# A change to a kernel

A Trainium2 kernel in raw Bass. Each change is traced through the code before it is run; then its result is given, and at the end why.

## The inputs

From the reference program:

~~~python
kernel_name = 'mk_vit_tower_d1_tok_img1024_r4_246456'
~~~

The reference program's inputs, by name, type and shape:

~~~text
x: float32 [64, 96, 96, 3]
L0_tok_W_proj: float32 [256, 768]
L0_tok_b_proj: float32 [256]
L0_tok_pos_emb: float32 [36, 256]
L0_attn_Wq: float32 [256, 1024]
L0_attn_Wk: float32 [256, 1024]
L0_attn_Wv: float32 [256, 1024]
L0_attn_Wb: float32 [256, 8]
L0_attn_Wa: float32 [256, 8]
L0_attn_Wo: float32 [1024, 256]
L0_attn_ln1_w: float32 [256]
L0_attn_ln1_b: float32 [256]
L0_attn_ln2_w: float32 [256]
L0_attn_ln2_b: float32 [256]
L0_attn_W1: float32 [256, 1024]
L0_attn_b1: float32 [1024]
L0_attn_W2: float32 [1024, 256]
L0_attn_b2: float32 [256]
L0_ffn_norm_w: float32 [256]
L0_ffn_router_w: float32 [256, 8]
L0_ffn_w1: float32 [8, 256, 512]
L0_ffn_w3: float32 [8, 256, 512]
L0_ffn_w2: float32 [8, 512, 256]
~~~

## The kernel

This version passes the check below. Parts that the changes do not touch are left out, as marked.

~~~python
from contextlib import ExitStack
import concourse.bass as bass
from concourse import mybir
ALU = mybir.AluOpType
ACT = mybir.ActivationFunctionType
F32 = mybir.dt.float32
F16 = mybir.dt.float16
U32 = mybir.dt.uint32
AX_X = mybir.AxisListType.X
IMAGES = 64
SEQ = 36
D = 256
PATCH = 768
H, DK = 8, 128
F = 1024
E, FE = 8, 512
UNIT_IMAGES = 8
UNITS = IMAGES // UNIT_IMAGES
UT = UNIT_IMAGES * SEQ
TPU = 3
TT = UT // TPU
TILES = UNITS * TPU
KD = D // 128
KP = PATCH // 128
BATCH_IMAGES = 128 // H
BATCHES = IMAGES // BATCH_IMAGES
GROUPS = [(0, 3), (3, 3), (6, 2)]
EPS = 1e-5
LOOPS = 2
L2_EPS = 1e-6
WS = 64.0
OS = 16.0
QS = 256.0
ONE = 1
# ... lines 35 to 41 stand in the diff
    "weights0": "loaded0 loaded1 hi_done lo_done consts made".split(),
    "weights1": "loaded0 loaded1 hi_done lo_done consts made".split(),
}
for _r in range(1, LOOPS + 1):
    SEMAPHORES[f"moe{_r}"] = """sq_act sum_ready root_ready zn_ready zt_ready zt_hi zt_lo logit_ready shifted exp_ready
        order picked counted spread_ready spread_used places_ready gathered0 gathered1 gathered2 gathered3 xt_ready xt_hi
        xt_lo up1_ready up3_ready silu_ready g_ready gt_ready gt_hi gt_lo y_ready y_taken scattered0 scattered1 back0 back1
        used base_ready out_stored stored0 stored1""".split()
class Chain:
    def __init__(self, engine, sem, per_turn=0):
        self.engine, self.sem, self.per_turn, self.n = engine, sem, per_turn, 0
        self.base = 0
    def turn(self, base):
        self.base, self.n = base, 0
    def link(self, ins):
# ... lines 57 to 62 stand in the diff
    return [(hi_a, hi_b), (lo_a, hi_b), (hi_a, lo_b)]
def load_weights(nc, ctx, m, jobs):
    with ExitStack() as own:
        stage = [own.enter_context(nc.sbuf_tensor(f"w{m.round}_stage{i}", [128, 2048], F32)) for i in range(2)]
        loaded0, loaded1, hi_done, lo_done, consts, made = m.sems[f"weights{m.round}"]
        loaded = [loaded0, loaded1]
        pieces = []
        for src, hi, lo, n in jobs:
            for a in range(0, n, 2048):
                b = min(n, a + 2048)
                pieces.append((src[:, a:b], hi[:, a:b], lo[:, a:b], b - a))
        block = own.enter_context(nc.Block())
        @block.sync
        def _(sp):
            for t, (src, _, _, n) in enumerate(pieces):
                if t >= 2:
                    sp.wait_ge(lo_done, t - 1)
                sp.dma_start(stage[t % 2][:, 0:n], src).then_inc(loaded[t % 2], 16)
            if m.first:
                for phase, names in SEMAPHORES.items():
                    for name, s in zip(names, m.sems[phase]):
                        if not phase.startswith("weights") and not name.startswith(DMA_SEMAPHORES):
                            sp.sem_inc(s, ONE)
# ... lines 86 to 89 left out
        def _(act):
            for t, (_, hi, _, n) in enumerate(pieces):
                act.wait_ge(loaded[t % 2], 16 * (t // 2 + 1))
                nc.scalar.activation(hi, stage[t % 2][:, 0:n], ACT.Copy, scale=WS).then_inc(hi_done, 1)
        @block.vector
        def _(dve):
            for t, (_, hi, lo, n) in enumerate(pieces):
                dve.wait_ge(hi_done, t + 1)
                nc.vector.scalar_tensor_tensor(lo, stage[t % 2][:, 0:n], WS, hi, ALU.mult, ALU.subtract).then_inc(lo_done, 1)
# ... lines 99 to 103 left out
        else:
            @block.gpsimd
            def _(pool):
                nc.gpsimd.memset(m.ident[:], 0.0).then_inc(made, 1)
                nc.gpsimd.memset(m.head_ones[:], 0.0).then_inc(made, 1)
                nc.gpsimd.memset(m.minus_half[:], -0.5).then_inc(made, 1)
                pool.wait_ge(made, 3)
                nc.gpsimd.affine_select(out=m.ident[:], in_=m.ident[:], compare_op=ALU.not_equal, fill=1.0,
                                        base=0, pattern=[[-1, 128]], channel_multiplier=1).then_inc(made, 1)
                nc.gpsimd.affine_select(out=m.head_ones[:], in_=m.head_ones[:], compare_op=ALU.not_equal, fill=1.0,
                                        base=0, pattern=[[-1, H], [1, H]], channel_multiplier=0).then_inc(made, 1)
# ... lines 115 to 121 left out
def route_constants(nc, pool, m, made):
# ... lines 123 to 127 left out
    nc.gpsimd.iota(m.expert_no[:], [[1, E]], base=0, channel_multiplier=0, **exact).then_inc(made, 1)
    nc.gpsimd.iota(m.by128[:], [[128, IMAGES * SEQ // 128]], base=0, channel_multiplier=0, **exact).then_inc(made, 1)
    nc.gpsimd.iota(m.tile_no[:], [[1, SLOT_TILES]], base=0, channel_multiplier=0, **exact).then_inc(made, 1)
    nc.gpsimd.iota(m.row_no[:], [[1, 128]], base=0, channel_multiplier=0, **exact).then_inc(made, 1)
    nc.gpsimd.iota(m.name_of[:], [[1, 2], [2 * TT, TILES]], base=1, channel_multiplier=2, **exact).then_inc(made, 1)
    nc.gpsimd.iota(m.spare_row[:], [[128, SLOT_TILES]], base=2 * IMAGES * SEQ, channel_multiplier=1, **exact).then_inc(made, 1)
    pool.wait_ge(made, 10)
    nc.gpsimd.affine_select(out=m.earlier[:], in_=m.earlier[:], compare_op=ALU.is_gt, fill=0.0, base=0,
                            pattern=[[1, TT]], channel_multiplier=-1).then_inc(made, 1)
    nc.gpsimd.affine_select(out=m.not_first[:], in_=m.not_first[:], compare_op=ALU.is_gt, fill=0.0, base=0,
                            pattern=[[0, E], [1, TILES]], channel_multiplier=0).then_inc(made, 1)
    pool.wait_ge(made, 12)
def normalise(nc, dve, chain, m, src, dst, turn, k):
    nc.vector.memset(m.carry[:], 0.0)
    for j in range(TPU):
        ins = nc.vector.bn_stats(m.stats[:, j, :], src(j))
    chain.link(ins)
    nc.vector.memset(m.carry[:], 0.0)
    for j in range(TPU):
        ins = nc.vector.bn_aggr(m.mv[:, j, :], m.stats[:, j, :])
    chain.link(ins)
    nc.vector.tensor_scalar(m.vareps[:], m.mv[:, :, 1], EPS, None, ALU.add).then_inc(m.var_ready, 1)
    dve.wait_ge(m.root_ready, ONE + turn * m.roots_per_turn + k)
    for j in range(TPU):
        ins = nc.vector.tensor_scalar(dst(j), src(j), m.mv[:, j, 0:1], m.rstd[:, j:j + 1], ALU.subtract, ALU.mult)
    chain.link(ins)
def roots(nc, pool, m, turns, per_turn):
    with nc.gpsimd.Fori(0, turns) as u:
        for k in range(per_turn):
            pool.wait_ge(m.var_ready, ONE + u * per_turn + (k + 1))
            nc.gpsimd.tensor_tensor(m.rstd[0:TT, :], m.vareps[0:TT, :], m.minus_half[0:TT, 0:TPU],
                                    ALU.pow).then_inc(m.root_ready, 1)
def phase_tokens(nc, m):
    with ExitStack() as own:
        def sb(name, shape, dt):
            return own.enter_context(nc.sbuf_tensor(f"t{m.round}_" + name, shape, dt))
        (x_loaded, x_hi, x_lo, tok_ready, tok_taken, m.var_ready, m.root_ready, n_ready, nt_ready, nt_hi, nt_lo,
         order) = m.sems["tokens"]
# ... lines 166 to 170 left out
        LINKS = 8
# ... lines 172 to 174 left out
        def _(sp):
            sp.dma_start(xin[:], m.x[0]).then_inc(x_loaded, 16)
            with nc.sync.Fori(1, UNITS) as u:
# ... lines 178 to 182 left out
        def _(act):
# ... lines 184 to 191 left out
            with nc.scalar.Fori(0, UNITS - 1) as u:
# ... lines 193 to 199 left out
        def _(pe):
# ... lines 201 to 221 left out
            with nc.tensor.Fori(0, UNITS - 1) as u:
# ... lines 223 to 226 left out
        def _(dve):
            chain = Chain(dve, order)
            def split_x(u):
                dve.wait_ge(x_hi, ONE + u + 1)
                dve.wait_ge(tok_ready, ONE + u)
                nc.vector.tensor_tensor(xl[:], xin[:], xh[:], ALU.subtract).then_inc(x_lo, 1)
            def norms(u):
                chain.turn(ONE + u * LINKS)
                dve.wait_ge(tok_ready, ONE + u + 1)
                nc.vector.scalar_tensor_tensor(m.h[:, u, :], tok_ps, 1.0 / WS, m.pos[:], ALU.mult, ALU.add).then_inc(tok_taken, 1)
                dve.wait_ge(tok_taken, ONE + u + 1)
                hv = lambda j: m.h[:, u, j * D:(j + 1) * D]
                nv = lambda j: m.n1[:, u, j * D:(j + 1) * D]
                chain.link(nc.vector.tensor_tensor(m.h[:, u, :], m.h[:, u, :], m.bproj[:], ALU.add))
                normalise(nc, dve, chain, m, hv, nv, u, 1)
                dve.wait_ge(nt_ready, ONE + u)
                normalise(nc, dve, chain, m, nv, lambda j: n_tok[:, j, :], u, 2)
                for j in range(TPU):
                    ins = nc.vector.tensor_tensor(n_tok[:, j, :], n_tok[:, j, :], m.ln1_w[:], ALU.mult)
                chain.link(ins)
                for j in range(TPU):
                    ins = nc.vector.tensor_tensor(n_tok[:, j, :], n_tok[:, j, :], m.ln1_b[:], ALU.add)
                ins.then_inc(n_ready, 1)
                assert chain.n == LINKS, chain.n
            def split_nt(u):
                dve.wait_ge(nt_hi, ONE + u + 1)
                nc.vector.tensor_tensor(m.nt_lo[:, u, :, :], nt_ps, m.nt_hi[:, u, :, :], ALU.subtract).then_inc(nt_lo, 1)
            split_x(0)
            with nc.vector.Fori(0, UNITS - 1) as u:
                split_x(u + 1)
                norms(u)
                split_nt(u)
            norms(UNITS - 1)
# ... lines 260 to 266 stand in the diff
            return own.enter_context(nc.sbuf_tensor("g_" + name, shape, dt))
        qks = [sb(f"qks{p}", [128, 2, UT], F32) for p in range(2)]
        sq = [sb(f"sq{p}", [128, UT], F32) for p in range(2)]
        gsb = [sb(f"gsb{p}", [128, 4, UNIT_IMAGES // 2, 2 * SEQ], F32) for p in range(2)]
        qn_sb = sb("qn_sb", [H, UT], F32)
        ba_sb = sb("ba_sb", [2 * H, UT], F32)
        gram = sb("gram", [128, SEQ, 2 * SEQ], F32)
        gate = sb("gate", [128, 2, SEQ], F32)
        qn, norm2, rk = sb("qn", [128, SEQ], F32), sb("norm2", [128, 2, SEQ], F32), sb("rk", [128, 2, SEQ], F32)
        beta_k = sb("beta_k", [128, SEQ], F32)
        pool_carry = sb("pool_carry", [128, 1], F32)
# ... lines 278 to 289 stand in the diff
            def project(u, h):
                p = h % 2
                pe.wait_ge(qk_act, ONE + u * H + max(h - 1, 0))
                for c, (whi, wlo) in enumerate([(m.wq_hi, m.wq_lo), (m.wk_hi, m.wk_lo)]):
                    terms = [t for k in range(KD) for t in passes(
                        whi[:, k * H * DK + h * DK:k * H * DK + (h + 1) * DK],
                        wlo[:, k * H * DK + h * DK:k * H * DK + (h + 1) * DK],
                        m.nt_hi[:, u, k, :], m.nt_lo[:, u, k, :])]
                    for i, (a, b) in enumerate(terms):
                        last = nc.tensor.matmul(m.ps[:, 2 * p + c, 0:UT], a, b, start=(i == 0), stop=(i == len(terms) - 1))
                last.then_inc(qk_ready, 1)
            def products(u, h):
                p = h % 2
                qh, ql = m.qk_hi[p], m.qk_lo[p]
                pe.wait_ge(qk_hi, ONE + u * H + h + 1)
                pe.wait_ge(qk_lo, ONE + u * H + h + 1)
                pe.wait_ge(gram_taken, ONE + u * H + max(h - 1, 0))
                for i in range(UNIT_IMAGES):
                    out = m.ps[64 * (i % 2):64 * (i % 2) + 64, 4 + p, (i // 2) * 72:(i // 2) * 72 + 72]
                    k0 = UT + i * SEQ
                    kh, kl = qh[:, k0:k0 + 64], ql[:, k0:k0 + 64]
                    rh = qh[:, 0:2 * UT].rearrange("p (c t) -> p c t", c=2)[:, :, i * SEQ:(i + 1) * SEQ]
                    rl = ql[:, 0:2 * UT].rearrange("p (c t) -> p c t", c=2)[:, :, i * SEQ:(i + 1) * SEQ]
                    for n, (a, b) in enumerate(passes(kh, kl, rh, rl)):
                        last = nc.tensor.matmul(out, a, b, start=(n == 0), stop=(n == 2))
                last.then_inc(gram_ready, 1)
                pe.wait_ge(sq_ready, ONE + u * H + h + 1)
                nc.tensor.matmul(m.ps[0:H, 6, 0:UT], m.head_ones[:, h, :], sq[p][:], start=(h == 0),
                                 stop=(h == H - 1)).then_inc(sq_used, 1)
            with nc.tensor.Fori(0, UNITS) as u:
# ... lines 320 to 322 left out
                    m.nt_hi[:, u, k, :], m.nt_lo[:, u, k, :])]
                for i, (a, b) in enumerate(terms):
                    last = nc.tensor.matmul(m.ps[0:2 * H, 7, 0:UT], a, b, start=(i == 0), stop=(i == len(terms) - 1))
                last.then_inc(small_ready, 1)
                project(u, 0)
                for h in range(1, H):
                    project(u, h)
                    products(u, h - 1)
                products(u, H - 1)
        @block.scalar
        def _(act):
            def take(u, h, first):
                if h % 4 == 0 and not first:
                    act.wait_ge(stored[h // 4], u * 128)
                act.wait_ge(gram_ready, ONE + u * H + h + 1)
                nc.scalar.activation(gsb[h // 4][:, h % 4, :, :].rearrange("p c n -> p (c n)"),
                                     m.ps[:, 4 + h % 2, 0:PAIRS * 72], ACT.Copy).then_inc(gram_taken, 1)
            def unit(u, first):
                act.wait_ge(small_ready, ONE + u + 1)
                if not first:
                    act.wait_ge(small_stored, u * 48)
                nc.scalar.activation(ba_sb[:], m.ps[0:2 * H, 7, 0:UT], ACT.Sigmoid, scale=1.0 / WS).then_inc(small_taken, 1)
                for h in range(H):
# ... lines 346 to 356 stand in the diff
                act.wait_ge(sq_used, ONE + u * H + H)
                nc.scalar.activation(qn_sb[:], m.ps[0:H, 6, 0:UT], ACT.Copy).then_inc(small_taken, 1)
            unit(0, True)
            with nc.scalar.Fori(1, UNITS) as u:
# ... lines 361 to 412 stand in the diff
            flat = lambda a: a.rearrange("p s t -> p (s t)")
            def low(b, slot):
                n, h, p = b * SLOTS + slot, slot % H, slot % 2
                dve.wait_ge(qk_hi, ONE + n + 1)
                dve.wait_ge(gram_ready, ONE + b * SLOTS + (H if slot >= H else 0) + max(h - 1, 0))
                nc.vector.tensor_tensor(m.qk_lo[p][:, 0:2 * UT].rearrange("p (c t) -> p c t", c=2), qks[p][:],
                                        m.qk_hi[p][:, 0:2 * UT].rearrange("p (c t) -> p c t", c=2), ALU.subtract).then_inc(qk_lo, 1)
            def squares(b):
                chain.turn(ONE + b * LINKS)
                dve.wait_ge(loaded, 64 * b + 64)
                diag = flat(gram[:])[:, SEQ:SEQ + (SEQ - 1) * (2 * SEQ + 1) + 1:2 * SEQ + 1]
                chain.link(nc.vector.tensor_scalar(norm2[:, 0, :], diag, L2_EPS, None, ALU.add))
                nc.vector.tensor_scalar(norm2[:, 1, :], qn[:], L2_EPS, None, ALU.add).then_inc(sums, 1)
# ... lines 426 to 441 stand in the diff
            def batch(b, solve):
# ... lines 443 to 454 stand in the diff
                    finish(b - 1)
            batch(0, False)
            with nc.vector.Fori(1, BATCHES) as b:
                batch(b, True)
            squares(BATCHES - 1)
            matrices(BATCHES - 1)
            for s in range(SEQ - 1, 0, -1):
                column(s)
            finish(BATCHES - 1)
        @block.sync
        def _(sp):
            def store_small(u):
                sp.wait_ge(small_taken, ONE + 2 * u + 1)
                settle(sp, small_taken)
                for c, dst in enumerate([m.beta_d, m.alpha_d]):
                    sp.dma_start(dst[u].rearrange("i h t -> h i t"),
                                 ba_sb[c * H:(c + 1) * H, :].rearrange("h (i t) -> h i t", t=SEQ)).then_inc(small_stored, 16)
            def store_grams(u):
                for b in range(2):
                    sp.wait_ge(gram_taken, ONE + u * H + 4 * b + 4)
                    settle(sp, gram_taken)
                    for par in range(2):
                        dst = m.gram_d[u].rearrange("(c par) h s n -> par h s c n", par=2)
                        for hh in range(4):
                            sp.dma_start(dst[par, 4 * b + hh], gsb[b][64 * par:64 * par + SEQ, hh, :, :]).then_inc(stored[b], 16)
                sp.wait_ge(small_taken, ONE + 2 * u + 2)
                settle(sp, small_taken)
                sp.dma_start(m.qn_d[u].rearrange("i h t -> h i t"),
                             qn_sb[:].rearrange("h (i t) -> h i t", t=SEQ)).then_inc(small_stored, 16)
            def load_batch(b):
                sp.wait_ge(small_stored, 96 * b + 96)
                sp.wait_ge(stored[0], 256 * b + 256)
                sp.wait_ge(stored[1], 256 * b + 256)
                settle(sp, stored[1])
                sp.dma_start(gate[:, 0, :], m.beta_b[b]).then_inc(loaded, 16)
                sp.dma_start(gate[:, 1, :], m.alpha_b[b]).then_inc(loaded, 16)
                sp.dma_start(qn[:], m.qn_b[b]).then_inc(loaded, 16)
                sp.dma_start(gram[:], m.gram_b[b]).then_inc(loaded, 16)
            def store_batch(b):
                dst = m.w_b[b]
# ... lines 495 to 500 stand in the diff
                    store_grams(2 * b + v)
            store_units(0)
# ... lines 503 to 510 stand in the diff
        def sb(name, shape, dt):
            return own.enter_context(nc.sbuf_tensor(f"m{m.round}_" + name, shape, dt))
        (w_loaded, v_ready, v_act, v_hi, v_lo, o_ready, o_hi, o_lo, wo_ready, x2_taken, n_ready, nt_ready, nt_hi, nt_lo,
         a_ready, a_act, a_hi, a_lo, y_ready, y_taken, order, m.var_ready, m.root_ready) = m.sems["mix"]
        m.roots_per_turn = 2
        vs = sb("vs", [128, 2, 512], F32)
        v_h = [sb(f"v_h{g}", [128, 1024], F16) for g in range(3)]
        v_l = [sb(f"v_l{g}", [128, 1024], F16) for g in range(3)]
        ot_h, ot_l = sb("ot_h", [128, H, UT], F16), sb("ot_l", [128, H, UT], F16)
        x2 = sb("x2", [TT, TPU * D], F32)
        n_tok = sb("n_tok", [TT, TPU, D], F32)
        ht_h, ht_l = sb("ht_h", [128, KD, UT], F16), sb("ht_l", [128, KD, UT], F16)
        a_s = [sb(f"a_s{p}", [128, UT], F32) for p in range(2)]
        at_h, at_l = sb("at_h", [128, F // 128, UT], F16), sb("at_l", [128, F // 128, UT], F16)
        tok_ps = m.ps[0:TT, 4:6, :].rearrange("p b n -> p (b n)")[:, 0:TPU * D]
        nt_ps = m.ps[:, 6:8, 0:UT]
        FC = F // 128
        VH = len(GROUPS) * 2
        LINKS = 9
        block = own.enter_context(nc.Block())
        @block.sync
        def _(sp):
            with nc.sync.Fori(0, UNITS) as u:
# ... lines 534 to 543 left out
        def _(pe):
# ... lines 545 to 584 left out
            def feed(u, mixed):
# ... lines 586 to 595 left out
                for f in range(FC):
                    if f == 0:
                        pe.wait_ge(o_hi, ONE + mixed * H)
                        pe.wait_ge(o_lo, ONE + mixed * H)
# ... lines 600 to 618 left out
            with nc.tensor.Fori(0, UNITS - 1) as u:
# ... lines 620 to 626 left out
        def _(act):
            def values(u):
                for t in range(VH):
# ... lines 630 to 633 left out
                    nc.scalar.activation(vs[0:rows, half, :], m.ps[0:rows, half, :], ACT.Silu, scale=1.0 / WS).then_inc(v_act, 1)
# ... lines 635 to 638 left out
            def heads(u):
                act.wait_ge(wo_ready, ONE + u)
                for h in range(H):
                    act.wait_ge(o_ready, ONE + u * H + h + 1)
                    nc.scalar.activation(ot_h[:, h, :], m.ps[:, 2 + h % 2, 0:UT], ACT.Copy, scale=OS / QS).then_inc(o_hi, 1)
            def feed(u):
# ... lines 645 to 648 left out
                for f in range(FC):
                    act.wait_ge(a_ready, ONE + u * FC + f + 1)
                    act.wait_ge(a_lo, ONE + u * FC + max(f - 1, 0))
                    nc.scalar.activation(a_s[f % 2][:], m.ps[:, 2 + f % 2, 0:UT], ACT.Gelu, scale=1.0 / WS,
# ... lines 653 to 657 left out
            with nc.scalar.Fori(0, UNITS - 1) as u:
# ... lines 659 to 663 left out
        def _(dve):
            chain = Chain(dve, order)
            def values(u):
                for t in range(VH):
# ... lines 668 to 670 left out
                    nc.vector.tensor_tensor(v_l[g][0:rows, half * 512:half * 512 + 512], vs[0:rows, half, :],
                                            v_h[g][0:rows, half * 512:half * 512 + 512], ALU.subtract).then_inc(v_lo, 1)
            def heads(u):
                for h in range(H):
                    dve.wait_ge(o_hi, ONE + u * H + h + 1)
                    nc.vector.scalar_tensor_tensor(ot_l[:, h, :], m.ps[:, 2 + h % 2, 0:UT], OS / QS, ot_h[:, h, :],
                                                   ALU.mult, ALU.subtract).then_inc(o_lo, 1)
            def second_norm(u):
                chain.turn(ONE + u * LINKS)
                dve.wait_ge(wo_ready, ONE + u + 1)
                nc.vector.scalar_tensor_tensor(x2[:], tok_ps, 1.0 / (WS * OS), m.n1[:, u, :], ALU.mult, ALU.add).then_inc(x2_taken, 1)
                dve.wait_ge(x2_taken, ONE + u + 1)
                normalise(nc, dve, chain, m, lambda j: x2[:, j * D:(j + 1) * D], lambda j: n_tok[:, j, :], u, 1)
                for j in range(TPU):
                    ins = nc.vector.tensor_tensor(n_tok[:, j, :], n_tok[:, j, :], m.ln2_w[:], ALU.mult)
                chain.link(ins)
                for j in range(TPU):
                    ins = nc.vector.tensor_tensor(n_tok[:, j, :], n_tok[:, j, :], m.ln2_b[:], ALU.add)
                ins.then_inc(n_ready, 1)
                chain.link(nc.vector.tensor_tensor(m.h[:, u, :], m.h[:, u, :], x2[:], ALU.add))
                for j in range(TPU):
                    ins = nc.vector.tensor_tensor(m.h[:, u, j * D:(j + 1) * D], m.h[:, u, j * D:(j + 1) * D], m.b2[:], ALU.add)
                chain.link(ins)
            def feed(u):
                dve.wait_ge(nt_hi, ONE + u + 1)
                nc.vector.tensor_tensor(ht_l[:], nt_ps, ht_h[:], ALU.subtract).then_inc(nt_lo, 1)
                for f in range(FC):
                    dve.wait_ge(a_hi, ONE + u * FC + f + 1)
                    nc.vector.tensor_tensor(at_l[:, f, :], a_s[f % 2][:], at_h[:, f, :], ALU.subtract).then_inc(a_lo, 1)
                dve.wait_ge(y_ready, ONE + u + 1)
                nc.vector.scalar_tensor_tensor(m.h[:, u, :], tok_ps, 1.0 / WS, m.h[:, u, :], ALU.mult, ALU.add).then_inc(y_taken, 1)
# ... lines 702 to 704 left out
                assert chain.n == LINKS, chain.n
            values(0)
            heads(0)
            with nc.vector.Fori(0, UNITS - 1) as u:
# ... lines 709 to 718 left out
def phase_moe(nc, m, last_round):
    sems = m.sems[f"moe{m.round}"]
    with ExitStack() as own:
        def sb(name, shape, dt):
            return own.enter_context(nc.sbuf_tensor(f"e{m.round}_" + name, shape, dt))
        (sq_act, sum_ready, root_ready, zn_ready, zt_ready, zt_hi, zt_lo, logit_ready, shifted, exp_ready, order, picked, counted,
         spread_ready, spread_used, places_ready, gathered0, gathered1, gathered2, gathered3, xt_ready, xt_hi, xt_lo,
         up1_ready, up3_ready, silu_ready, g_ready, gt_ready, gt_hi, gt_lo, y_ready, y_taken, scattered0, scattered1,
         back0, back1, used, base_ready, out_stored, stored0, stored1) = sems
        gathered, scattered, back, zn_stored = [gathered0, gathered1, gathered2, gathered3], [scattered0, scattered1], [back0, back1], [stored0, stored1]
# ... lines 729 to 736 left out
        total, inv, den = sb("total", [TT, TILES], F32), sb("inv", [TT, TILES], F32), sb("den", [TT, TILES], F32)
# ... lines 738 to 747 left out
        tiles, upto, before = sb("tiles", [TT, E], F32), sb("upto", [TT, E], F32), sb("before", [TT, E], F32)
# ... lines 749 to 774 left out
        def _(sp):
            with nc.sync.Fori(0, UNITS // 2) as i:
# ... lines 777 to 792 left out
        def _(pool):
            pool.wait_ge(sum_ready, 1 + ONE)
            nc.gpsimd.tensor_tensor(rms[:], ssv[:], m.minus_half[0:TT, 0:TILES], ALU.pow).then_inc(root_ready, 1)
# ... lines 796 to 817 left out
        def expert_loop(engine, body):
            body(0, 0, None, True, True)
            body(1, 1, None, True, True)
            with engine.Fori(1, (Q - 3) // 2) as i:
# ... lines 822 to 827 left out
        def _(pe):
# ... lines 829 to 865 left out
            def rows_over(q, buf, nth):
                pe.wait_ge(gathered[buf], nth * 16 + 16)
                pe.wait_ge(xt_hi, q + ONE)
                pe.wait_ge(xt_lo, q + ONE)
                for k in range(KD):
                    last = nc.tensor.transpose(m.ps[:, XT, k * 128:(k + 1) * 128], xs[buf][:, k * 128:(k + 1) * 128], m.ident[:])
# ... lines 872 to 918 left out
            with nc.tensor.Fori(0, (Q - 3) // 4) as i:
# ... lines 920 to 925 left out
        def _(act):
            for u in range(UNITS):
                last = nc.scalar.activation(scratch[2][:], m.n1[:, u, 2 * D:3 * D], ACT.Square, accum_out=ss[:, u * TPU + 2:u * TPU + 3])
# ... lines 929 to 940 left out
            def gated(q, p):
                act.wait_ge(up1_ready, q + (1 + ONE))
                nc.scalar.activation(si[p][:], m.ps[:, 2 * p, :], ACT.Silu, scale=1.0 / WS).then_inc(silu_ready, 1)
# ... lines 944 to 957 left out
        def _(dve):
            chain = Chain(dve, order)
            chain.turn(ONE)
            for u in range(UNITS):
                for j in range(2):
                    z = m.n1[:, u, j * D:(j + 1) * D]
                    ins = nc.vector.scalar_tensor_tensor(scratch[j][:], z, 1.0, z, ALU.mult, ALU.mult,
                                                         accum_out=ss[:, u * TPU + j:u * TPU + j + 1])
                chain.link(ins)
            dve.wait_ge(sq_act, UNITS + ONE)
            nc.vector.tensor_scalar(ssv[:], ss[:], 1.0 / D, RMS_EPS, ALU.mult, ALU.add).then_inc(sum_ready, 1)
            dve.wait_ge(root_ready, 1 + ONE)
            def normed(u):
# ... lines 971 to 974 left out
                for j in range(TPU):
                    ins = nc.vector.scalar_tensor_tensor(stage[b][:, j, :], m.n1[:, u, j * D:(j + 1) * D],
                                                         rms[:, u * TPU + j:u * TPU + j + 1], m.norm_w[:], ALU.mult, ALU.mult)
                ins.then_inc(zn_ready, 1)
            normed(0)
            for u in range(UNITS):
# ... lines 981 to 983 left out
                nc.vector.tensor_tensor(zt_l[u % 2][:], m.ps[:, 2 * (u % 2):2 * (u % 2) + 2, 0:UT], zt_h[u % 2][:], ALU.subtract).then_inc(zt_lo, 1)
            dve.wait_ge(logit_ready, UNITS + ONE)
            chain.link(nc.vector.tensor_scalar(flat(logit[:]), log_ps, 1.0 / WS, None, ALU.mult))
            for t in range(TILES):
                ins = nc.vector.max(top[:, t, :], logit[:, t, :])
            chain.link(ins)
            for t in range(TILES):
                ins = nc.vector.max_index(index[:, t, :], top[:, t, :], logit[:, t, :])
            chain.link(ins)
            chain.link(nc.vector.tensor_copy(pick[:], index[:, :, 0:2]))
            for c in range(2):
                ins = nc.vector.tensor_tensor(mask[c][:], pick[:, :, c].unsqueeze(1).to_broadcast([TT, E, TILES]),
                                              m.expert_no[:].unsqueeze(2).to_broadcast([TT, E, TILES]), ALU.is_equal)
            chain.link(ins)
            nc.vector.tensor_tensor(both[:], mask[0][:], mask[1][:], ALU.add).then_inc(picked, 1)
            nc.vector.tensor_tensor(ex[:], logit[:], top[:, :, 0:1].to_broadcast([TT, TILES, E]), ALU.subtract).then_inc(shifted, 1)
            dve.wait_ge(counted, 1 + ONE)
            chain.link(nc.vector.tensor_copy(flat(counts[:]), cnt_ps))
            chain.link(nc.vector.tensor_tensor_scan(flat(running[:]), flat(m.not_first[:]), flat(counts[:]), 0.0, ALU.mult, ALU.add))
            n_e = running[:, :, TILES - 1]
            chain.link(nc.vector.tensor_tensor(more[:], n_e.unsqueeze(2).to_broadcast([TT, E, TPE]),
                                               m.by128[:].unsqueeze(1).to_broadcast([TT, E, TPE]), ALU.is_gt))
            chain.link(nc.vector.tensor_reduce(tiles[:], more[:], AX_X, ALU.add))
            chain.link(nc.vector.tensor_tensor_scan(upto[:], m.ones_row[:], tiles[:], 0.0, ALU.mult, ALU.add))
            chain.link(nc.vector.tensor_tensor(before[:], upto[:], tiles[:], ALU.subtract))
            chain.link(nc.vector.tensor_scalar(before[:], before[:], 128.0, None, ALU.mult))
            chain.link(nc.vector.tensor_tensor(flat(place[:]), pre_ps, flat(running[:]), ALU.add))
            chain.link(nc.vector.tensor_tensor(place[:], place[:], counts[:], ALU.subtract))
            chain.link(nc.vector.tensor_tensor(place[:], place[:], before[:].unsqueeze(2).to_broadcast([TT, E, TILES]), ALU.add))
            for c in range(2):
                chain.link(nc.vector.tensor_tensor(chosen[:], mask[c][:], place[:], ALU.mult))
# ... lines 1015 to 1020 left out
            for n, (c, t0) in enumerate(STEPS):
                if n >= 2:
                    dve.wait_ge(spread_used, n - 1 + ONE)
                nc.vector.tensor_tensor(at_row[n % 2][:], m.row_no[:].unsqueeze(1).to_broadcast([TT, TC, 128]),
                                        row_f[:, c, t0:t0 + TC].unsqueeze(2).to_broadcast([TT, TC, 128]), ALU.is_equal)
                chain.link(nc.vector.tensor_tensor(at_tile[n % 2][:], m.tile_no[:].unsqueeze(1).to_broadcast([TT, TC, Q]),
                                                   tile_f[:, c, t0:t0 + TC].unsqueeze(2).to_broadcast([TT, TC, Q]), ALU.is_equal))
                nc.vector.tensor_tensor(at_tile[n % 2][:], at_tile[n % 2][:], m.name_of[:, c, t0:t0 + TC].unsqueeze(2).to_broadcast([TT, TC, Q]),
                                        ALU.mult).then_inc(spread_ready, 1)
            shape = [1, SLOT_TILES, E]
            chain.link(nc.vector.tensor_tensor(past[:], m.tile_no[0:1].unsqueeze(2).to_broadcast(shape),
                                               upto[0:1].unsqueeze(1).to_broadcast(shape), ALU.is_ge))
# ... lines 1033 to 1041 left out
            chain.link(nc.vector.tensor_tensor(empty[:], empty[:], m.spare_row[:], ALU.mult))
# ... lines 1043 to 1046 left out
            chain.link(nc.vector.reciprocal(inv[:], total[:]))
            for c in range(2):
                chain.link(nc.vector.tensor_tensor(chosen[:].rearrange("p e t -> p t e"), ex[:], mask[c][:].rearrange("p e t -> p t e"), ALU.mult))
                chain.link(nc.vector.tensor_reduce(score[:, c, :], chosen[:].rearrange("p e t -> p t e"), AX_X, ALU.add))
                chain.link(nc.vector.tensor_tensor(score[:, c, :], score[:, c, :], inv[:], ALU.mult))
            chain.link(nc.vector.scalar_tensor_tensor(den[:], score[:, 0, :], GATE_EPS, score[:, 1, :], ALU.add, ALU.add))
            chain.link(nc.vector.reciprocal(den[:], den[:]))
            for c in range(2):
                chain.link(nc.vector.tensor_tensor(gate[c][:], score[:, c, :], den[:], ALU.mult))
            def rows_in(q, p):
                dve.wait_ge(xt_hi, q + (1 + ONE))
                nc.vector.tensor_tensor(xt_l[p][:], m.ps[:, XT, 0:D], xt_h[p][:], ALU.subtract).then_inc(xt_lo, 1)
            def gated(q, p):
                dve.wait_ge(silu_ready, q + (1 + ONE))
                dve.wait_ge(up3_ready, q + (1 + ONE))
                nc.vector.scalar_tensor_tensor(g[p][:], m.ps[:, 2 * p + 1, :], 1.0 / WS, si[p][:], ALU.mult, ALU.mult).then_inc(g_ready, 1)
            def body(q, p, i, more_rows, more_up):
# ... lines 1064 to 1066 left out
                nc.vector.tensor_tensor(gt_l[:], m.ps[:, GT, :], gt_h[:], ALU.subtract).then_inc(gt_lo, 1)
# ... lines 1068 to 1072 left out
                nc.vector.tensor_scalar(ys[p][:], m.ps[:, Y, 0:D], 1.0 / WS, None, ALU.mult).then_inc(y_taken, 1)
# ... lines 1074 to 1079 left out
            for u in range(UNITS):
                dve.wait_ge(back[u % 2], 16 * (u // 2 + 1))
                for c in range(2):
                    for j in range(TPU):
                        z = total_out[:, u, j * D:(j + 1) * D]
                        ins = nc.vector.scalar_tensor_tensor(z, yb[u % 2][:, j, c, :], gate[c][:, u * TPU + j:u * TPU + j + 1], z, ALU.mult, ALU.add)
                    if c == 0:
                        chain.link(ins)
                    else:
                        ins.then_inc(used, 1)
# ... lines 1090 to 1092 left out
def build(nc, a, out):
    ctx = ExitStack()
    with ctx:
        m = Memory()
        m.out = out
        def sb(name, shape, dt):
            return ctx.enter_context(nc.sbuf_tensor(name, shape, dt))
        m.x = a["x"]
        m.round = 0
        m.sems = {k: [ctx.enter_context(nc.semaphore(f"{k}_{n}")) for n in names] for k, names in SEMAPHORES.items()}
        m.ps = ctx.enter_context(nc.psum_tensor("ps", [128, 8, 512], F32))
        m.ident, m.minus_half = sb("ident", [128, 128], F32), sb("minus_half", [128, 2 * SEQ], F32)
# ... lines 1105 to 1113 left out
        batch = "(b v) i h t -> b (v i h) t"
        m.gram_b = m.gram_d.rearrange("(b v) i h s n -> b (v i h) s n", v=2)
        m.w_b = m.w_d.rearrange("(b v) i h s n -> b (v i h) s n", v=2)
        m.beta_b, m.alpha_b, m.qn_b = (t.rearrange(batch, v=2) for t in (m.beta_d, m.alpha_d, m.qn_d))
        with ExitStack() as att:
            def sa(name, shape, dt):
                return att.enter_context(nc.sbuf_tensor(name, shape, dt))
# ... lines 1121 to 1148 left out
        with ExitStack() as moe:
            def sm(name, shape, dt):
                return moe.enter_context(nc.sbuf_tensor(name, shape, dt))
# ... lines 1152 to 1210 left out
~~~

## The check

Each version is built for the chip and then run in the instruction-level simulator with its race detector on. The run must end, and the outputs must be finite and agree with the reference within bounds. A version can fail by a data race, a semaphore race, a deadlock, NaN or inf, wrong values, a read of memory that it has not written, or a refusal by the build. The simulator fills memory that was never written with NaN and refuses most reads of bytes that still belong to an earlier tile.

## Change 1, to the kernel above

~~~diff
--- before.py
+++ after.py
@@ -35,7 +35,7 @@
 DMA_SEMAPHORES = ("gathered", "scattered", "back", "stored", "out_stored", "small_stored", "w_stored", "w_loaded", "x_loaded", "loaded")
 SEMAPHORES = {
     "grams": """qk_ready qk_act qk_hi qk_lo sq_ready sq_used gram_ready gram_taken small_ready small_taken sums inv masks
-        scaled order mixed stored0 stored1 small_stored loaded w_stored""".split(),
+        scaled order built mixed w_free stored0 stored1 small_stored loaded w_stored""".split(),
     "tokens": """x_loaded x_hi x_lo tok_ready tok_taken var_ready root_ready n_ready nt_ready nt_hi nt_lo order""".split(),
     "mix": """w_loaded v_ready v_act v_hi v_lo o_ready o_hi o_lo wo_ready x2_taken n_ready nt_ready nt_hi nt_lo
         a_ready a_act a_hi a_lo y_ready y_taken order var_ready root_ready""".split(),
@@ -57,6 +57,10 @@
         self.n += 1
         ins.then_inc(self.sem, 1)
         self.engine.wait_ge(self.sem, self.base + self.n)
+    def behind(self, ins):
+        self.n += 1
+        ins.then_inc(self.sem, 1)
+        self.engine.wait_ge(self.sem, self.base + self.n - 1)
 def settle(engine, sem):
     engine.wait_ge(sem, 0)
 def passes(hi_a, lo_a, hi_b, lo_b):
@@ -260,7 +264,7 @@
             split_nt(UNITS - 1)
 def phase_grams(nc, m):
     (qk_ready, qk_act, qk_hi, qk_lo, sq_ready, sq_used, gram_ready, gram_taken, small_ready, small_taken, sums, inv, masks,
-     scaled, order, mixed, stored0, stored1, small_stored, loaded, w_stored) = m.sems["grams"]
+     scaled, order, built, mixed, w_free, stored0, stored1, small_stored, loaded, w_stored) = m.sems["grams"]
     stored = [stored0, stored1]
     with ExitStack() as own:
         def sb(name, shape, dt):
@@ -278,12 +282,12 @@
         decay = sb("decay", [128, SEQ, SEQ], F32)
         mask_alpha, mask_beta = sb("mask_alpha", [128, SEQ, SEQ], F32), sb("mask_beta", [128, SEQ, SEQ], F32)
         at, wt = mask_alpha, mask_beta
-        prod = sb("prod", [128, SEQ * SEQ // 4], F32)
+        prod = [sb(f"prod{i}", [128, SEQ * SEQ // 8 + SEQ], F32) for i in range(2)]
         w_out = sb("w_out", [128, SEQ, 2 * SEQ], F16)
         PAIRS = UNIT_IMAGES // 2
         SLOTS = 2 * H
-        FIRST = 6
-        LINKS = 5 + 2 * (SEQ - 1)
+        LOADED, BUILD = 3, 7
+        LINKS = 4 + 4 * (SEQ - 2) + 2 + 1
         block = own.enter_context(nc.Block())
         @block.tensor
         def _(pe):
@@ -346,11 +350,12 @@
                     p = h % 2
                     act.wait_ge(qk_ready, ONE + u * H + h + 1)
                     act.wait_ge(qk_lo, ONE + u * H + max(h - 1, 0))
-                    act.wait_ge(sq_ready, ONE + u * H + max(h - 1, 0))
                     nc.scalar.activation(qks[p][:], m.ps[:, 2 * p:2 * p + 2, 0:UT], ACT.Silu, scale=1.0 / WS).then_inc(qk_act, 1)
                     act.wait_ge(qk_act, ONE + u * H + h + 1)
                     act.wait_ge(gram_ready, ONE + u * H + max(h - 1, 0))
                     nc.scalar.activation(m.qk_hi[p][:, 0:2 * UT].rearrange("p (c t) -> p c t", c=2), qks[p][:], ACT.Copy).then_inc(qk_hi, 1)
+                    act.wait_ge(sq_used, ONE + u * H + max(h - 1, 0))
+                    nc.scalar.activation(sq[p][:], qks[p][:, 0, :], ACT.Square).then_inc(sq_ready, 1)
                     if h > 0:
                         take(u, h - 1, first)
                 take(u, H - 1, first)
@@ -361,52 +366,29 @@
                 unit(u, False)
         @block.gpsimd
         def _(pool):
-            def square(b, slot):
-                n, h = b * SLOTS + slot, slot % H
-                pool.wait_ge(qk_act, ONE + n + 1)
-                pool.wait_ge(sq_used, ONE + b * SLOTS + (H if slot >= H else 0) + max(h - 1, 0))
-                nc.gpsimd.tensor_tensor(sq[h % 2][:], qks[h % 2][:, 0, :], qks[h % 2][:, 0, :], ALU.mult).then_inc(sq_ready, 1)
             def decays(b):
                 pool.wait_ge(loaded, 64 * b + 64)
+                pool.wait_ge(mixed, ONE + b)
                 nc.gpsimd.tensor_tensor(pool_carry[:], m.minus_half[:, 0:1], m.minus_half[:, 0:1], ALU.mult)
                 nc.gpsimd.affine_select(out=mask_alpha[:], in_=gate[:, 1, :].unsqueeze(1).to_broadcast([128, SEQ, SEQ]),
                                         compare_op=ALU.is_gt, fill=0.0, base=0, pattern=[[-1, SEQ], [1, SEQ]],
                                         channel_multiplier=0).then_inc(masks, 1)
-            def inverse_roots(b):
+            def inverse_root(b, c):
+                nc.gpsimd.tensor_tensor(rk[:, c, :], norm2[:, c, :], m.minus_half[:, 0:SEQ], ALU.pow).then_inc(inv, 1)
+            with nc.gpsimd.Fori(0, BATCHES) as b:
+                decays(b)
                 pool.wait_ge(sums, ONE + b + 1)
-                nc.gpsimd.tensor_tensor(rk[:].rearrange("p c t -> p (c t)"), norm2[:].rearrange("p c t -> p (c t)"),
-                                        m.minus_half[:], ALU.pow).then_inc(inv, 1)
-                pool.wait_ge(inv, ONE + 2 * b + 1)
+                inverse_root(b, 0)
+                pool.wait_ge(inv, ONE + 3 * b + 1)
                 nc.gpsimd.tensor_tensor(beta_k[:], gate[:, 0, :], rk[:, 0, :], ALU.mult).then_inc(inv, 1)
-            def starts(b):
-                pool.wait_ge(inv, ONE + 2 * b + 2)
+                pool.wait_ge(inv, ONE + 3 * b + 2)
                 nc.gpsimd.tensor_tensor(pool_carry[:], m.minus_half[:, 0:1], m.minus_half[:, 0:1], ALU.mult)
                 nc.gpsimd.affine_select(out=mask_beta[:], in_=beta_k[:].unsqueeze(2).to_broadcast([128, SEQ, SEQ]),
                                         compare_op=ALU.is_equal, fill=0.0, base=0, pattern=[[-1, SEQ], [1, SEQ]],
                                         channel_multiplier=0).then_inc(masks, 1)
-            def scale(b, c):
-                part = gram[:, :, SEQ:2 * SEQ] if c == 0 else gram[:, :, 0:SEQ]
-                nc.gpsimd.tensor_tensor(part, part, rk[:, c, :].unsqueeze(1).to_broadcast([128, SEQ, SEQ]), ALU.mult).then_inc(scaled, 1)
-            def batch(b, solve):
-                for slot in range(SLOTS):
-                    square(b, slot)
-                    if solve:
-                        if slot == FIRST - 3:
-                            decays(b - 1)
-                            inverse_roots(b - 1)
-                        if slot == FIRST - 2:
-                            starts(b - 1)
-                            scale(b - 1, 0)
-                        if slot == FIRST - 1:
-                            scale(b - 1, 1)
-            batch(0, False)
-            with nc.gpsimd.Fori(1, BATCHES) as b:
-                batch(b, True)
-            decays(BATCHES - 1)
-            inverse_roots(BATCHES - 1)
-            starts(BATCHES - 1)
-            scale(BATCHES - 1, 0)
-            scale(BATCHES - 1, 1)
+                kk = gram[:, :, SEQ:2 * SEQ]
+                nc.gpsimd.tensor_tensor(kk, kk, rk[:, 0, :].unsqueeze(1).to_broadcast([128, SEQ, SEQ]), ALU.mult).then_inc(scaled, 1)
+                inverse_root(b, 1)
         @block.vector
         def _(dve):
             chain = Chain(dve, order)
@@ -426,16 +408,27 @@
             def matrices(b):
                 dve.wait_ge(masks, ONE + 2 * b + 2)
                 chain.link(nc.vector.tensor_tensor_scan(flat(decay[:]), flat(mask_alpha[:]), flat(mask_beta[:]), 0.0, ALU.mult, ALU.add))
-                dve.wait_ge(scaled, ONE + 2 * b + 2)
+                dve.wait_ge(scaled, ONE + b + 1)
                 chain.link(nc.vector.tensor_tensor(at[:], decay[:], gram[:, :, SEQ:2 * SEQ], ALU.mult))
-                chain.link(nc.vector.tensor_tensor(wt[:], decay[:], gram[:, :, 0:SEQ], ALU.mult))
+                nc.vector.tensor_tensor(wt[:], decay[:], gram[:, :, 0:SEQ], ALU.mult).then_inc(built, 1)
+                dve.wait_ge(built, ONE + b + 1)
             def column(s):
-                n = SEQ - s
-                share = prod[:, 0:s * n].rearrange("p (c t) -> p c t", t=n)
-                chain.link(nc.vector.tensor_tensor(share, wt[:, s, s:SEQ].unsqueeze(1).to_broadcast([128, s, n]),
-                                                   at[:, 0:s, s].unsqueeze(2).to_broadcast([128, s, n]), ALU.mult))
-                chain.link(nc.vector.tensor_tensor(wt[:, 0:s, s:SEQ], wt[:, 0:s, s:SEQ], share, ALU.subtract))
+                n, far = SEQ - s, s // 2
+                parts = [(prod[0], far, s), (prod[1], 0, far)] if far else [(prod[0], 0, s)]
+                link = chain.behind if far else chain.link
+                for buf, c0, c1 in parts:
+                    share = buf[:, 0:(c1 - c0) * n].rearrange("p (c t) -> p c t", t=n)
+                    link(nc.vector.tensor_tensor(share, wt[:, s, s:SEQ].unsqueeze(1).to_broadcast([128, c1 - c0, n]),
+                                                 at[:, c0:c1, s].unsqueeze(2).to_broadcast([128, c1 - c0, n]), ALU.mult))
+                for buf, c0, c1 in parts:
+                    share = buf[:, 0:(c1 - c0) * n].rearrange("p (c t) -> p c t", t=n)
+                    link(nc.vector.tensor_tensor(wt[:, c0:c1, s:SEQ], wt[:, c0:c1, s:SEQ], share, ALU.subtract))
+                if s == 2:
+                    dve.wait_ge(order, chain.base + chain.n)
             def finish(b):
+                dve.wait_ge(inv, ONE + 3 * b + 3)
+                chain.link(nc.vector.tensor_tensor(wt[:], wt[:], rk[:, 1, :].unsqueeze(1).to_broadcast([128, SEQ, SEQ]), ALU.mult))
+                dve.wait_ge(w_free, ONE + b)
                 chain.link(nc.vector.tensor_scalar(w_out[:, :, 0:SEQ], wt[:], QS, None, ALU.mult))
                 nc.vector.scalar_tensor_tensor(w_out[:, :, SEQ:2 * SEQ], wt[:], QS, w_out[:, :, 0:SEQ], ALU.mult, ALU.subtract).then_inc(mixed, 1)
                 assert chain.n == LINKS, chain.n
@@ -443,12 +436,12 @@
                 for slot in range(SLOTS):
                     low(b, slot)
                     if solve:
-                        if slot == FIRST - 3:
+                        if slot == LOADED:
                             squares(b - 1)
-                        if slot == FIRST - 1:
+                        if slot == BUILD:
                             matrices(b - 1)
-                        if slot >= FIRST:
-                            todo, k = SLOTS - FIRST, slot - FIRST
+                        if slot >= BUILD:
+                            todo, k = SLOTS - BUILD, slot - BUILD
                             for i in range((SEQ - 1) * k // todo, (SEQ - 1) * (k + 1) // todo):
                                 column(SEQ - 1 - i)
                 if solve:
@@ -495,6 +488,7 @@
                 sp.wait_ge(mixed, ONE + b + 1)
                 sp.dma_start(dst, w_out[:]).then_inc(w_stored, 16)
                 sp.wait_ge(w_stored, 16 * b + 16)
+                sp.sem_inc(w_free, 1)
             def store_units(b):
                 for v in range(2):
                     store_small(2 * b + v)
@@ -503,8 +497,9 @@
             load_batch(0)
             with nc.sync.Fori(1, BATCHES) as b:
                 store_units(b)
+                sp.wait_ge(built, ONE + b)
+                load_batch(b)
                 store_batch(b - 1)
-                load_batch(b)
             store_batch(BATCHES - 1)
 def phase_mix(nc, m):
     with ExitStack() as own:
~~~

### Trace

1. The hunks in order.
- Semaphores: "grams" gains `built` and `w_free`.
- `Chain.behind`: increments, then waits for `n - 1`.
- Unpacking: follows the new list.
- `prod` becomes two buffers of 198 floats; `FIRST` becomes `LOADED, BUILD = 3, 7`; `LINKS` changes.
- ACT: the `sq_ready` wait goes, and a Square into `sq[p]` with a `sq_used` wait comes in.
- Pool: squares go. One loop does decays, root 0, `beta_k`, starts, the kk scaling and root 1; `inv` rises 3 per batch, `scaled` 1.
- DVE: `built`, split columns, query scaling moved to `finish`, `w_free` wait, new slots.
- SP: `sem_inc(w_free, 1)`; `load_batch(b)` goes before `store_batch(b - 1)` behind `built`.

2. Do the new semaphores start at ONE? The initial loop skips "weights" phases and names beginning with `DMA_SEMAPHORES`. Neither `built` nor `w_free` begins with any entry (`w_stored` and `w_loaded` differ), so both get 1. Names listed: 6+6+23+12+23+2·41 = 152. List and unpacking agree in order.

3. `LINKS`. squares gives 1 and matrices gives 2 (scan, `at`). Columns 35..2 give 34·4 = 136, column 1 gives 2, and `finish` gives 2. The sum is 143; the constant is 4+136+2+1 = 143. The assertion holds.

4. `prod` size. The far part needs ceil(s/2)·(36−s): s=19 gives 170, s=17 gives 171, s=15 gives 168. 198 suffices. The near part peaks at 162. Growth is 288 bytes per partition.

5. Is `behind` enough, given that the Trainium skill's VectorE page says back-to-back instructions do not make a same-engine read-after-write safe? Take s=35, far=17.
- M0 writes `prod[0]` for rows 17..34; issuing it is followed by a wait for the `at` link.
- M1 writes `prod[1]` for rows 0..16; the wait then covers M0.
- S0 subtracts `prod[0]` from rows 17..34 while M1 may still run. M1 reads wt row 35, outside S0's rows. The wait then covers M1.
- S1 writes rows 0..16 while S0 may run: disjoint. The wait then covers S0.
- Next s=34, far=17: M0' reads wt row 34, written by S0 (complete), and writes `prod[0]`, whose reader S0 is complete. Only S1 may be in flight, on rows 0..16 and `prod[1]`. The wait then covers S1.
- M1' overwrites `prod[1]` after S1 is complete. S0' touches rows 17..33, including rows last written by S0, complete.

6. When far shrinks, as s=18 (far 9) to s=17 (far 8), S0' touches row 8, last written by S1. S1 was waited for after M0', so that is ordered. Row s−1 always lies in the far part, since s//2 ≤ s−1 for s ≥ 2.
At s=2, far=1: S1 writes row 0, then `dve.wait_ge(order, chain.base + chain.n)` drains all. s=1 has far=0 and uses `link`. `low` calls between columns touch only `qks`, `qk_hi` and `qk_lo`. Ordered throughout.

7. Slot shares: todo=9, k=0..8, boundaries 35k//9 from 0 to 35; every column is issued once.

8. Moved scaling. Originally query columns t of `gram[:, :, 0:SEQ]` were multiplied by `rk[:, 1, t]`. The recurrence is wt[c,t] −= wt[s,t]·at[c,s], linear in each t, and `at` uses only the kk part. Multiplying column t at the end is the same in exact arithmetic; entries below the diagonal stay zero. fp32 rounding differs slightly, and the fp16 split comes after the scaling. Values stand.

9. `rk` and `norm2`. Pool waits `sums` ONE+b+1; DVE's first norm was linked before the second incremented `sums`, so both halves exist. Root 0 gives `inv` 3b+1, `beta_k` 3b+2, root 1 3b+3, each matched by its wait. kk reads `rk[:, 0]` after the 3b+2 wait.
Can squares(b+1) overwrite `norm2[:, 1]` during root 1 of b? `finish(b)` waits `inv, ONE + 3 * b + 3` first. Can root 1 of b+1 overwrite `rk[:, 1]` during `finish(b)`? Pool waits for sums of b+1, issued after `finish(b)`'s linked multiply. `beta_k` and `rk[:, 0]` are likewise protected by `masks` and `scaled`, which DVE awaits before the next squares.

10. `mask_alpha` is `at`. Pool now runs freely ahead, but `decays(b)` waits `mixed, ONE + b`: b=0 meets the initial 1; b=1 needs `finish(0)`. `mixed` is on the last reader of `wt`, after all columns. `mask_beta` is written later still.

11. ACT square. It reads `qks[p]` after `wait_ge(qk_act, ONE + u*H + h + 1)`. It overwrites `sq[p]` after `sq_used` uH+max(h−1,0): h=0 and h=1 need all of the prior unit, h=7 needs six, hence head 5. Correct for two buffers.
The removed `sq_ready` wait protected `qks[p]` from Pool's read. Its reader is now ACT itself; the queue is strict FIFO, and the wait for Silu h+1's completion, issued after square h, precedes Silu h+2. DVE's read keeps its `qk_lo` wait. `[128, 288]` fp32 in SBUF is legal for ACT.

12. Could ACT and PE block? Square h needs products(h−2), which PE issues before project(h). That needs square h−2 and `gram_taken` uH+max(h−3,0), already provided by earlier takes. products(h−1) follows and needs square h−1. No cycle.

13. Moved load. `load_batch(b)` overwrites `gram`, `gate` and `qn` of b−1 after `built` ≥ ONE+b, i.e. the `wt` build of b−1 complete. Before that, DVE linked `at`, squares read `qn` and the diagonal, `scaled` closed Pool's in-place gram, and `masks` closed both gate reads. `rk[:, 1]` is not reloaded. The `loaded` waits of b−1, in Pool and DVE, both precede `built`, so the new increments cannot meet them.

14. `w_out`. `finish(b)` waits `w_free, ONE + b`; SP increments only after `wait_ge(w_stored, 16 * b + 16)`. `finish(0)` passes at 1, `finish(1)` needs store 0 landed, `finish(3)` store 2.

15. Deadlock over SP, four batches. b=1: SP does store_units(1); DVE batch(1) reaches slot 7 with load 0 done and raises `built` to 2. SP loads 1, then waits `mixed` ≥ 2 from `finish(0)`, which needs only `w_free` 1. Middle, b=2: squares(1) uses load 1, already issued; `finish(1)` needs `w_free` 2 from store 0, issued at the end of SP turn 1. Last: load 3 follows `built` 4 from matrices(2) inside DVE batch(3); the tail squares(3) uses it, and `finish(3)` needs store 2, which needs only `finish(2)`. ACT takes wait on stores of earlier units, which SP makes before any later wait. No cycle.

16. Weighing. No fault is found. The riskiest access is M0' reading row s−1 and rewriting `prod[0]` with S1 in flight; `self.engine.wait_ge(self.sem, self.base + self.n - 1)` after S1, with the far part first, closes it. The early gram reload is closed by `sp.wait_ge(built, ONE + b)`. The forecast is a pass; some risk remains in lines left out.

Verdict before the run: it passes the check (chance of passing: 88 in 100).

### Result

The version passed the check.

## Why change 1 passed

A near version failed with a data race:

~~~text
RaceCondition: Single-core race (core 0)
WRITE(g_mask_alpha) without proper synchronization with prior op READ(g_mask_alpha) which is DVE instruction #764, but this WRITE is only synchronized with DVE instructions through #763.
Prior Instruction I-2093 : DVE TensorTensor out=[dt.float32@g_prod0_set:[[198, 128], [1, 64]]] in=[dt.float32@g_mask_beta_set+148:[[1296, 128], [0, 2], [1, 32]], dt.float32@g_mask_alpha_set+76:[[1296, 128], [36, 2], [0, 32]]] op=AluOpType.mult  update:S[grams_order]++1
[cut]
~~~

From that version to this one (the hunks that bear on the fault; 5 others are left out):

~~~diff
--- before.py
+++ after.py
@@ -366,50 +367,27 @@
         @block.gpsimd
         def _(pool):
-            def square(b, slot):
-                n, h = b * SLOTS + slot, slot % H
-                pool.wait_ge(qk_act, ONE + n + 1)
-                pool.wait_ge(sq_used, ONE + b * SLOTS + (H if slot >= H else 0) + max(h - 1, 0))
-                nc.gpsimd.tensor_tensor(sq[h % 2][:], qks[h % 2][:, 0, :], qks[h % 2][:, 0, :], ALU.mult).then_inc(sq_ready, 1)
             def decays(b):
                 pool.wait_ge(loaded, 64 * b + 64)
+                pool.wait_ge(mixed, ONE + b)
                 nc.gpsimd.tensor_tensor(pool_carry[:], m.minus_half[:, 0:1], m.minus_half[:, 0:1], ALU.mult)
                 nc.gpsimd.affine_select(out=mask_alpha[:], in_=gate[:, 1, :].unsqueeze(1).to_broadcast([128, SEQ, SEQ]),
                                         compare_op=ALU.is_gt, fill=0.0, base=0, pattern=[[-1, SEQ], [1, SEQ]],
                                         channel_multiplier=0).then_inc(masks, 1)
-            def inverse_roots(b):
+            def inverse_root(b, c):
+                nc.gpsimd.tensor_tensor(rk[:, c, :], norm2[:, c, :], m.minus_half[:, 0:SEQ], ALU.pow).then_inc(inv, 1)
+            with nc.gpsimd.Fori(0, BATCHES) as b:
+                decays(b)
                 pool.wait_ge(sums, ONE + b + 1)
-                nc.gpsimd.tensor_tensor(rk[:].rearrange("p c t -> p (c t)"), norm2[:].rearrange("p c t -> p (c t)"),
-                                        m.minus_half[:], ALU.pow).then_inc(inv, 1)
-                pool.wait_ge(inv, ONE + 2 * b + 1)
+                inverse_root(b, 0)
+                pool.wait_ge(inv, ONE + 3 * b + 1)
                 nc.gpsimd.tensor_tensor(beta_k[:], gate[:, 0, :], rk[:, 0, :], ALU.mult).then_inc(inv, 1)
-            def starts(b):
-                pool.wait_ge(inv, ONE + 2 * b + 2)
+                pool.wait_ge(inv, ONE + 3 * b + 2)
                 nc.gpsimd.tensor_tensor(pool_carry[:], m.minus_half[:, 0:1], m.minus_half[:, 0:1], ALU.mult)
                 nc.gpsimd.affine_select(out=mask_beta[:], in_=beta_k[:].unsqueeze(2).to_broadcast([128, SEQ, SEQ]),
                                         compare_op=ALU.is_equal, fill=0.0, base=0, pattern=[[-1, SEQ], [1, SEQ]],
                                         channel_multiplier=0).then_inc(masks, 1)
-            def scale(b, c):
-                part = gram[:, :, SEQ:2 * SEQ] if c == 0 else gram[:, :, 0:SEQ]
-                nc.gpsimd.tensor_tensor(part, part, rk[:, c, :].unsqueeze(1).to_broadcast([128, SEQ, SEQ]), ALU.mult).then_inc(scaled, 1)
-            def batch(b, solve):
-                for slot in range(SLOTS):
-                    square(b, slot)
-                    if solve:
-                        if slot == FIRST - 3:
-                            decays(b - 1)
-                            inverse_roots(b - 1)
-                        if slot == FIRST - 2:
-                            starts(b - 1)
-                            scale(b - 1, 0)
-                        if slot == FIRST - 1:
-                            scale(b - 1, 1)
-            batch(0, False)
-            with nc.gpsimd.Fori(1, BATCHES) as b:
-                batch(b, True)
-            decays(BATCHES - 1)
-            inverse_roots(BATCHES - 1)
-            starts(BATCHES - 1)
-            scale(BATCHES - 1, 0)
-            scale(BATCHES - 1, 1)
+                kk = gram[:, :, SEQ:2 * SEQ]
+                nc.gpsimd.tensor_tensor(kk, kk, rk[:, 0, :].unsqueeze(1).to_broadcast([128, SEQ, SEQ]), ALU.mult).then_inc(scaled, 1)
+                inverse_root(b, 1)
         @block.vector
         def _(dve):
~~~

The change detaches Pool from the solve. Besides its own waits on the stores, `load_batch(b)` now stands behind `built` and no longer behind `mixed`, so `loaded` no longer implies that the previous solve is over. `at` is `mask_alpha`, and every `column(s)` reads it. The line that keeps `decays(b)` off it is `pool.wait_ge(mixed, ONE + b)`: batch 0 passes on the initial 1, and batch 1 needs `finish(0)`, whose last instruction follows linked readers. `mask_beta`, which is `wt`, is written later in the same Pool turn.

The near version has no such wait. Its message names a read with output `[1, 64]`, `mask_beta` at +148 and `mask_alpha` at +76. That is the far product of `column(4)`: rows 2 and 3, n = 32. Whether the solve's columns start at slot 6 or at slot 7 (the near version's constant is not printed), it is the first instruction after `low(b, 15)`, so #763 is likely that `low`. The write is likely the trailing `decays(BATCHES - 1)`. Its load waits for stored grams, hence for `gram_ready` and the last `qk_lo`, which proves `low` done but not the columns. In the kernel before the change, `store_batch(b - 1)`, with its `mixed` wait, stood before `load_batch(b)` and covered this.

The rule is the message's: a write must be ordered behind the prior read.

On a chip. No chip run of this version is shown, and a pass in the simulator leaves that open.

The trace in hindsight. The forecast was right. Step 10 decided it: it identified `mask_alpha` as `at` and closed the overwrite with `decays(b)` waiting `mixed, ONE + b`. Step 13 supplied the other half, the load that now depends on `built`. Recounted and correct: 152 semaphores, `LINKS` 143, the 171-float peak in a 198-float buffer, growth of 288 bytes. Step 16 named the in-flight column pair as the riskiest access; the near run shows a break at the `mask_alpha` reuse instead, already closed in step 10. Step 15 did not walk Pool's new `mixed` wait; it closes, since `finish(0)` needs only Pool's batch 0 work. The pass settles the simulator's view of the chain, the load order and the progress of all queues.

To carry over. When a load is moved ahead of a store whose wait also ordered another engine, list every buffer, aliases included, that the load's semaphore used to protect, and check that each overwriting engine has its own wait for the last reader.
